# A change to a kernel

A Trainium2 kernel in Tile for eight cores. Each change is traced through the code before it is run; then its result is given, and at the end why.

## The inputs

From the reference program:

~~~python
kernel_name = 'mk_decoder_postln_d1_seqx_r8_6158b8'
~~~

The reference program's inputs, by name, type and shape, before any split over the cores:

~~~text
x: bfloat16 [32, 64, 128]
ctx_1024: bfloat16 [32, 64, 128]
L0_attn_in_proj_w: bfloat16 [384, 128]
L0_attn_in_proj_b: bfloat16 [384]
L0_attn_out_proj_w: bfloat16 [128, 128]
L0_attn_out_proj_b: bfloat16 [128]
L0_xattn_Wq: bfloat16 [128, 128]
L0_xattn_bq: bfloat16 [128]
L0_xattn_Wk: bfloat16 [128, 128]
L0_xattn_bk: bfloat16 [128]
L0_xattn_Wv: bfloat16 [128, 128]
L0_xattn_bv: bfloat16 [128]
L0_xattn_Wo: bfloat16 [128, 128]
L0_xattn_bo: bfloat16 [128]
L0_ffn_sW1: bfloat16 [1, 128, 512]
L0_ffn_sb1: bfloat16 [1, 512]
L0_ffn_sW2: bfloat16 [1, 512, 128]
L0_ffn_sb2: bfloat16 [1, 128]
L0_ffn_rW1: bfloat16 [15, 128, 256]
L0_ffn_rb1: bfloat16 [15, 256]
L0_ffn_rW2: bfloat16 [15, 256, 128]
L0_ffn_rb2: bfloat16 [15, 128]
L0_ffn_gW: bfloat16 [128, 15]
L0_ffn_gb: bfloat16 [15]
~~~

## The kernel

This version passes the check below. Lines that stand in the diff are not repeated here, as marked.

~~~python
from concourse import mybir
import numpy as np
import ml_dtypes
AF = mybir.ActivationFunctionType
ALU = mybir.AluOpType
AX = mybir.AxisListType
BF = mybir.dt.bfloat16
F32 = mybir.dt.float32
EPS = 1e-5
def input_shard_spec():
    ax = ("core_a", "core_b", "hbm")
    return {"x": (None, ax, None), "ctx_1024": (ax, None, None)}
# ... lines 13 to 411 stand in the diff
~~~

## The check

Each version is built for the chip and then run in the instruction-level simulator with its race detector on. The run must end, and the outputs must be finite and agree with the reference within bounds. A version can fail by a data race, a semaphore race, a deadlock, NaN or inf, wrong values, a read of memory that it has not written, or a refusal by the build. The simulator fills memory that was never written with NaN and refuses most reads of bytes that still belong to an earlier tile. Tile gives a tile its slot at its first write; tiles of one tag take their slots in the order in which the code first writes them, while other ready work may be reordered; a deadlock over slots is found when the kernel is built.

## Change 1, to the kernel above

~~~diff
--- before.py
+++ after.py
@@ -13,399 +13,441 @@
 def _consts():
     p = np.arange(128)
     ident = np.eye(128)
-    negi = -np.eye(128)
     maskq = ((p[:, None] % 32) // 8 == np.arange(4)[None, :]).astype(np.float64)
-    selq = (p[:, None] % 32 == np.arange(32)[None, :]).astype(np.float64)
-    mask2 = (p[:, None] // 32 == np.arange(4)[None, :]).astype(np.float64)
     sel = np.zeros((128, 8, 32))
     for g in range(4):
         for b in range(8):
             sel[32 * g + b, b, :] = -1.0
-    parts = [ident, negi, maskq, selq, mask2, sel.reshape(128, 256), 2.0 * ident]
+    res = np.eye(128)
+    res[0:127, 127] = -1.0
+    res[127, :] = 0.0
+    parts = [ident, maskq, -ident, sel.reshape(128, 256), res, 2.0 * res]
     return np.concatenate(parts, axis=1).astype(ml_dtypes.bfloat16)
 def kernel(tc, ins, outs):
+    with tc.manual_schedule():
+        _body(tc, ins, outs)
+def _body(tc, ins, outs):
     nc = tc.nc
     out = outs[0]
-    MM = nc.tensor.matmul
+    V, A, G, SP = nc.vector, nc.scalar, nc.gpsimd, nc.sync
     def mm(o, l, r, start=True, stop=True, tp=None):
-        return MM(o, lhsT=l, rhs=r, start=start, stop=stop, skip_group_check=True, tile_position=tp)
-    cnp = _consts()
-    cd = nc.inline_tensor(cnp, name="kconsts")
+        return nc.tensor.matmul(o, lhsT=l, rhs=r, start=start, stop=stop, skip_group_check=True, tile_position=tp)
+    T = nc.tensor.transpose
+    cd = nc.inline_tensor(_consts(), name="kconsts")
     with tc.sbuf_pool(name="sb", bufs=1) as pool, tc.psum_pool(name="ps", bufs=1) as pp:
         def sb(name, shape, dt=BF):
             return pool.tile(shape, dt, name=name)
         def ps(name, shape, bank, dt=F32):
             return pp.tile(shape, dt, name=name, offset=2048 * bank)
-        nc.scalar.preload_act_table_set("natural_log_exp_and_others")
         xs = sb("xs", [128, 2, 128])
         xv = ins["x"].rearrange("s (t b) e -> t b s e", t=2)
-        for t in range(2):
-            nc.sync.dma_start(out=xs[:, t, :], in_=xv[t])
-        ct = sb("ct", [128, cnp.shape[1]])
-        nc.scalar.dma_start(out=ct[:], in_=cd[:, :])
+        ct = sb("ct", [128, 516])
         ws = sb("ws", [128, 3, 128])
-        nc.sync.dma_start(out=ws[:], in_=ins["L0_attn_in_proj_w"].rearrange("(k p) i -> p k i", p=128))
         inb = sb("inb", [1, 384])
-        nc.scalar.dma_start(out=inb[:], in_=ins["L0_attn_in_proj_b"][:].unsqueeze(0))
         cs = sb("cs", [128, 2, 128])
-        nc.sync.dma_start(out=cs[:], in_=ins["ctx_1024"].rearrange("n t e -> (n t) e").rearrange("(t p) e -> p t e", p=128))
         wos = sb("wos", [128, 128])
-        nc.sync.dma_start(out=wos[:], in_=ins["L0_attn_out_proj_w"][:, :])
+        wx = sb("wx", [128, 2, 128])
+        NW = 512 + 3840
+        W = sb("W", [128, NW + 144])
+        Wb = sb("Wb", [128, NW + 144])
+        bxt = sb("bxt", [16, 2, 4, 32])
+        wop = sb("wop", [128, 4, 128])
+        res = sb("res", [128, 2, 128])
         ob = sb("ob", [1, 128])
-        nc.gpsimd.dma_start(out=ob[:], in_=ins["L0_attn_out_proj_b"][:].unsqueeze(0))
-        wx = sb("wx", [128, 3, 128])
-        for i, k in enumerate(("q", "k", "v")):
-            nc.sync.dma_start(out=wx[:, i, :], in_=ins["L0_xattn_W" + k][:, :])
-        bxt = sb("bxt", [16, 3, 4, 32])
-        nc.vector.memset(bxt[:], 0.0)
-        for i, k in enumerate(("q", "k", "v")):
+        rb2 = sb("rb2", [15, 128])
+        w2s = sb("w2s", [128, 4, 128])
+        w2r = sb("w2r", [128, 15, 2, 128])
+        A.dma_start(out=ct[:], in_=cd[:, 0:516])
+        for t in range(2):
+            SP.dma_start(out=xs[:, t, :], in_=xv[t])
+        A.dma_start(out=inb[:], in_=ins["L0_attn_in_proj_b"][:].unsqueeze(0))
+        A.preload_act_table_set("natural_log_exp_and_others")
+        SP.dma_start(out=ws[:], in_=ins["L0_attn_in_proj_w"].rearrange("(k p) i -> p k i", p=128))
+        SP.dma_start(out=wos[:], in_=ins["L0_attn_out_proj_w"][:, :])
+        SP.dma_start(out=cs[:], in_=ins["ctx_1024"].rearrange("n t e -> (n t) e").rearrange("(t p) e -> p t e", p=128))
+        for i, k in enumerate(("k", "v")):
+            SP.dma_start(out=wx[:, i, :], in_=ins["L0_xattn_W" + k][:, :])
+        SP.dma_start(out=W[0:127, NW + 16:NW + 144], in_=ins["L0_xattn_Wq"][0:127, :])
+        SP.dma_start(out=Wb[0:127, NW + 16:NW + 144], in_=ins["L0_xattn_Wq"][127:128, :].to_broadcast([127, 128]))
+        SP.dma_start(out=W[0:127, 0:512], in_=ins["L0_ffn_sW1"][0, 0:127, :])
+        SP.dma_start(out=Wb[0:127, 0:512], in_=ins["L0_ffn_sW1"][0, 127:128, :].to_broadcast([127, 512]))
+        for e0, e1 in ((0, 7), (7, 15)):
+            c = slice(512 + 256 * e0, 512 + 256 * e1)
+            n = e1 - e0
+            SP.dma_start(out=W[0:127, c].rearrange("d (e f) -> d e f", e=n),
+                         in_=ins["L0_ffn_rW1"][e0:e1, 0:127, :].rearrange("e d f -> d e f"))
+            SP.dma_start(out=Wb[0:127, c].rearrange("d (e f) -> d e f", e=n),
+                         in_=ins["L0_ffn_rW1"][e0:e1, 127:128, :].rearrange("e d f -> d e f").to_broadcast([127, n, 256]))
+        SP.dma_start(out=w2s[:], in_=ins["L0_ffn_sW2"][0].rearrange("(p k) d -> p k d", k=4))
+        SP.dma_start(out=w2r[:], in_=ins["L0_ffn_rW2"].rearrange("e (p j) d -> p e j d", j=2))
+        ones = sb("ones", [1, 256])
+        V.memset(ones[:], 1.0)
+        epst = sb("epst", [128, 1], F32)
+        V.memset(epst[:], EPS)
+        nm = sb("nm", [128, 4, 32])
+        V.memset(nm[:], 0.0)
+        vX = sb("vX", [128, 2, 4, 4, 9])
+        V.memset(vX[:, :, :, :, 8:9], 1.0)
+        x1n = sb("x1n", [128, 2, 128])
+        V.memset(x1n[:, :, 127:128], 1.0)
+        x2n = [sb(f"x2n{p}", [128, 128]) for p in range(2)]
+        for p in range(2):
+            V.memset(x2n[p][:, 127:128], 1.0)
+        V.memset(bxt[:], 0.0)
+        G.memset(wop[:], 0.0)
+        G.dma_start(out=ob[:], in_=ins["L0_attn_out_proj_b"][:].unsqueeze(0))
+        G.dma_start(out=W[127:128, NW + 16:NW + 144], in_=ins["L0_xattn_bq"][:].unsqueeze(0))
+        for i, k in enumerate(("k", "v")):
             src = ins["L0_xattn_b" + k].rearrange("(c d) -> c d", d=8)
-            nc.gpsimd.dma_start(out=bxt[:, i, :, 0:8], in_=src.unsqueeze(1).to_broadcast([16, 4, 8]))
-        wop = sb("wop", [128, 4, 128])
-        nc.gpsimd.memset(wop[:], 0.0)
+            G.dma_start(out=bxt[:, i, :, 0:8], in_=src.unsqueeze(1).to_broadcast([16, 4, 8]))
+        G.dma_start(out=res[0:127], in_=cd[0:127, 516:772].rearrange("p (a c) -> p a c", a=2))
+        G.dma_start(out=res[127:128, 0, :], in_=ins["L0_xattn_bo"][:].unsqueeze(0))
+        G.dma_start(out=res[127:128, 1, :], in_=ins["L0_ffn_sb2"][:, :])
         wo4 = ins["L0_xattn_Wo"].rearrange("(g c d) e -> g d c e", g=4, c=4)
         for g in range(4):
-            nc.gpsimd.dma_start(out=wop[32 * g:32 * g + 8, :, :], in_=wo4[g])
-        xbo = sb("xbo", [1, 128])
-        nc.gpsimd.dma_start(out=xbo[:], in_=ins["L0_xattn_bo"][:].unsqueeze(0))
-        gw = sb("gw", [128, 15])
-        nc.gpsimd.dma_start(out=gw[:], in_=ins["L0_ffn_gW"][:, :])
-        gb = sb("gb", [1, 15])
-        nc.gpsimd.dma_start(out=gb[:], in_=ins["L0_ffn_gb"][:].unsqueeze(0))
-        sb1 = sb("sb1", [1, 512])
-        nc.gpsimd.dma_start(out=sb1[:], in_=ins["L0_ffn_sb1"][:, :])
-        rb1 = sb("rb1", [1, 15 * 256])
-        nc.gpsimd.dma_start(out=rb1[:], in_=ins["L0_ffn_rb1"].rearrange("e f -> (e f)").unsqueeze(0))
-        sb2 = sb("sb2", [1, 128])
-        nc.gpsimd.dma_start(out=sb2[:], in_=ins["L0_ffn_sb2"][:, :])
-        rb2 = sb("rb2", [15, 128])
-        nc.gpsimd.dma_start(out=rb2[:], in_=ins["L0_ffn_rb2"][:, :])
-        w1s = sb("w1s", [128, 512])
-        nc.sync.dma_start(out=w1s[:], in_=ins["L0_ffn_sW1"][0])
-        w1r = sb("w1r", [128, 15, 256])
-        w2s = sb("w2s", [128, 4, 128])
-        w2r = sb("w2r", [128, 15, 2, 128])
-        nc.sync.dma_start(out=w1r[:], in_=ins["L0_ffn_rW1"].rearrange("e d f -> d e f"))
-        nc.sync.dma_start(out=w2s[:], in_=ins["L0_ffn_sW2"][0].rearrange("(p k) d -> p k d", k=4))
-        nc.sync.dma_start(out=w2r[:], in_=ins["L0_ffn_rW2"].rearrange("e (p j) d -> p e j d", j=2))
+            G.dma_start(out=wop[32 * g:32 * g + 8, :, :], in_=wo4[g])
+        G.dma_start(out=W[0:127, NW:NW + 15], in_=ins["L0_ffn_gW"][0:127, :])
+        G.dma_start(out=Wb[0:127, NW:NW + 15], in_=ins["L0_ffn_gW"][127:128, :].to_broadcast([127, 15]))
+        G.dma_start(out=W[127:128, NW:NW + 15], in_=ins["L0_ffn_gb"][:].unsqueeze(0))
+        G.dma_start(out=W[127:128, 0:512], in_=ins["L0_ffn_sb1"][:, :])
+        G.dma_start(out=W[127:128, 512:NW], in_=ins["L0_ffn_rb1"].rearrange("e f -> (e f)").unsqueeze(0))
+        G.dma_start(out=rb2[:], in_=ins["L0_ffn_rb2"][:, :])
+        def fold(a, b):
+            V.tensor_tensor(W[0:127, a:b], W[0:127, a:b], Wb[0:127, a:b], ALU.subtract)
         ident = ct[:, 0:128]
-        negi = ct[:, 128:256]
-        maskq = ct[:, 256:260]
-        selq = ct[:, 260:292]
-        mask2 = ct[:, 292:296]
-        sel = ct[:, 296:552]
-        ident2 = ct[:, 552:680]
-        ones = sb("ones", [1, 512])
-        nc.vector.memset(ones[:], 1.0)
+        maskq = ct[:, 128:132]
+        negi = ct[:, 132:260]
+        sel = ct[:, 260:516]
         maskf = sb("maskf", [128, 4], F32)
-        nc.vector.tensor_copy(maskf[:], maskq)
-        epst = sb("epst", [128, 1], F32)
-        nc.vector.memset(epst[:], EPS)
-        mhalf = sb("mhalf", [128, 1], F32)
-        nc.vector.memset(mhalf[:], -0.5)
-        pxT = ps("pxT", [128, 256], 4, BF)
-        for t in range(2):
-            nc.tensor.transpose(pxT[:, 128 * t:128 * t + 128], xs[:, t, :], ident)
+        V.tensor_copy(maskf[:], maskq)
         xT = sb("xT", [128, 256])
-        nc.vector.tensor_copy(xT[:], pxT[:])
-        pwT = ps("pwT", [128, 3, 128], 5, BF)
-        for k in range(3):
-            nc.tensor.transpose(pwT[:, k, :], ws[:, k, :], ident)
+        for t in range(2):
+            pxT = ps(f"pxT{t}", [128, 128], 4 if t == 0 else 2, BF)
+            T(pxT[:], xs[:, t, :], ident)
+            V.tensor_copy(xT[:, 128 * t:128 * t + 128], pxT[:])
+        pwT = ps("pwT", [128, 2, 128], 5, BF)
+        pwV = ps("pwV", [128, 128], 3, BF)
+        for k in range(2):
+            T(pwT[:, k, :], ws[:, k, :], ident)
+        T(pwV[:], ws[:, 2, :], ident)
         wT = sb("wT", [128, 3, 128])
-        nc.scalar.copy(wT[:], pwT[:])
+        A.copy(wT[:, 0:2], pwT[:])
+        V.tensor_copy(wT[:, 2], pwV[:])
         pQ = ps("pQ", [128, 256], 6)
-        mm(pQ[:], wT[:, 0, :], xT[:], stop=False)
-        mm(pQ[:], inb[:, 0:128], ones[:, 0:256], start=False)
         pK = ps("pK", [128, 256], 7)
-        mm(pK[:], wT[:, 1, :], xT[:], stop=False)
-        mm(pK[:], inb[:, 128:256], ones[:, 0:256], start=False)
         pV = ps("pV", [128, 2, 128], 4)
+        mm(pQ[:], inb[:, 0:128], ones[:, 0:256], stop=False)
+        mm(pK[:], inb[:, 128:256], ones[:, 0:256], stop=False)
+        mm(pQ[:], wT[:, 0, :], xT[:], start=False)
+        mm(pK[:], wT[:, 1, :], xT[:], start=False)
         for bh in range(2):
-            mm(pV[:, bh, :], xT[:, 128 * bh:128 * bh + 128], wT[:, 2, :], start=(bh == 0), stop=False)
-            mm(pV[:, bh, :], ones[:, 0:128], inb[:, 256:384], start=False)
+            mm(pV[:, bh, :], ones[:, 0:128], inb[:, 256:384], start=(bh == 0), stop=False)
+        for bh in range(2):
+            mm(pV[:, bh, :], xT[:, 128 * bh:128 * bh + 128], wT[:, 2, :], start=False)
         kT = sb("kT", [128, 8, 32])
-        nc.scalar.copy(kT[:].rearrange("p b s -> p (b s)"), pK[:])
         qbd = sb("qbd", [128, 8, 4, 32])
-        nc.vector.tensor_tensor(
-            qbd[:, :, 0:2].rearrange("p b h s -> p h b s"),
-            pQ[:].rearrange("p (b s) -> p b s", b=8).unsqueeze(1).to_broadcast([128, 2, 8, 32]),
-            maskq[:, 0:2].unsqueeze(2).unsqueeze(3).to_broadcast([128, 2, 8, 32]), ALU.mult)
+        pQv = pQ[:].rearrange("p (b s) -> p b s", b=8)
+        V.tensor_tensor(qbd[:, :, 0:2].rearrange("p b h s -> p h b s"), pQv.unsqueeze(1).to_broadcast([128, 2, 8, 32]),
+                        maskq[:, 0:2].unsqueeze(2).unsqueeze(3).to_broadcast([128, 2, 8, 32]), ALU.mult)
         for h in (2, 3):
-            nc.scalar.activation(qbd[:, :, h], pQ[:].rearrange("p (b s) -> p b s", b=8), AF.Copy, scale=maskf[:, h:h + 1])
-        vX = sb("vX", [128, 2, 4, 33])
-        nc.gpsimd.memset(vX[:, :, :, 32:33], 1.0)
-        nc.vector.tensor_copy(vX[:, :, :, 0:32], pV[:].rearrange("p a (h c) -> p a h c", h=4))
-        S1 = ps("S1", [128, 4, 512], 0)
+            A.activation(qbd[:, :, h], pQv, AF.Copy, scale=maskf[:, h:h + 1])
+        A.copy(kT[:].rearrange("p b s -> p (b s)"), pK[:])
+        wop_perm = sb("wosp", [128, 4, 4, 8])
+        G.tensor_copy(wop_perm[:], wos[:].rearrange("o (hq h d) -> o h hq d", hq=4, h=4))
+        pcT = ps("pcT", [128, 256], 3, BF)
+        for t in range(2):
+            T(pcT[:, 128 * t:128 * t + 128], cs[:, t, :], ident)
+        cT = sb("cT", [128, 256])
+        V.tensor_copy(cT[:], pcT[:])
+        V.tensor_copy(vX[:, :, :, :, 0:8], pV[:].rearrange("p a (q h d) -> p a q h d", q=4, h=4))
+        S1a = ps("S1a", [128, 4, 512], 0)
         for hq in range(4):
             r = slice(32 * hq, 32 * hq + 32)
             for b in range(8):
-                mm(S1[:, hq, 32 * b:32 * b + 32], qbd[r, b].rearrange("p h s -> p (h s)"), kT[r, b, :], tp=(32 * hq, 0))
-        nm = sb("nm", [128, 4, 32])
-        nc.gpsimd.memset(nm[:], 0.0)
+                mm(S1a[:, hq, 32 * b:32 * b + 32], qbd[r, b].rearrange("p h s -> p (h s)"), kT[r, b, :], tp=(32 * hq, 0))
+        poW = ps("poW", [128, 128], 5, BF)
+        T(poW[:], wop_perm[:].rearrange("o h q d -> o (h q d)"), ident)
+        owT = sb("owT", [128, 128])
+        A.copy(owT[:], poW[:])
+        S1b = ps("S1b", [128, 4, 512], 4)
+        for hq in range(4):
+            r = slice(32 * hq, 32 * hq + 32)
+            for bh in range(2):
+                for b4 in range(4):
+                    b = 4 * bh + b4
+                    mm(S1b[32 * b4:32 * b4 + 32, hq, 128 * bh:128 * bh + 128], kT[r, b, :],
+                       qbd[r, b].rearrange("p h s -> p (h s)"), start=(bh == 0), stop=False, tp=(32 * hq, 32 * b4))
         for a in range(2):
-            nc.vector.tensor_reduce(
-                nm[:, 2 * a:2 * a + 2, 0:8],
-                S1[:, 2 * a:2 * a + 2, 0:256].rearrange("p q (b k) -> p q b k", k=32), AX.X, ALU.max)
-        pnT = ps("pnT", [128, 128], 5, BF)
-        nc.tensor.transpose(pnT[:], nm[:].rearrange("p q b -> p (q b)"), ident)
+            V.tensor_reduce(nm[:, 2 * a:2 * a + 2, 0:8],
+                            S1a[:, 2 * a:2 * a + 2, 0:256].rearrange("p q (b k) -> p q b k", k=32), AX.X, ALU.max)
+        pnT = ps("pnT", [128, 128], 0, BF)
+        T(pnT[:], nm[:].rearrange("p q b -> p (q b)"), ident)
         nmT = sb("nmT", [128, 128])
-        nc.vector.tensor_copy(nmT[:], pnT[:])
+        V.tensor_copy(nmT[:], pnT[:])
         pT = sb("pT", [128, 4, 256])
         for hq in range(4):
             r = slice(32 * hq, 32 * hq + 32)
             for bh in range(2):
                 for b4 in range(4):
                     b = 4 * bh + b4
-                    mm(S1[32 * b4:32 * b4 + 32, hq, 256 + 128 * bh:384 + 128 * bh], kT[r, b, :],
-                       qbd[r, b].rearrange("p h s -> p (h s)"), start=(bh == 0), stop=False, tp=(32 * hq, 32 * b4))
-            for bh in range(2):
-                for b4 in range(4):
-                    b = 4 * bh + b4
-                    mm(S1[32 * b4:32 * b4 + 32, hq, 256 + 128 * bh:384 + 128 * bh], sel[r, 32 * b:32 * b + 32],
+                    mm(S1b[32 * b4:32 * b4 + 32, hq, 128 * bh:128 * bh + 128], sel[r, 32 * b:32 * b + 32],
                        nmT[r, :], start=False, tp=(32 * hq, 32 * b4))
         for a in range(2):
-            nc.scalar.activation(pT[:, 2 * a:2 * a + 2, :], S1[:, 2 * a:2 * a + 2, 256:512], AF.Exp, scale=8.0 ** -0.5)
-        A1 = ps("A1", [128, 4, 512], 4)
-        for b4 in range(4):
-            r = slice(32 * b4, 32 * b4 + 32)
+            A.activation(pT[:, 2 * a:2 * a + 2, :], S1b[:, 2 * a:2 * a + 2, 0:256], AF.Exp, scale=8.0 ** -0.5)
+        fold(NW + 16, NW + 144)
+        fold(0, 2304)
+        A1 = ps("A1", [128, 4, 512], 0)
+        for hq in range(4):
             for bh in range(2):
-                for hq in range(4):
-                    o = (bh * 4 + hq) * 33
-                    mm(A1[:, b4, o:o + 33], pT[r, hq, 128 * bh:128 * bh + 128], vX[r, bh, hq, :], tp=(32 * b4, 0))
-        Av = A1[:, :, 0:264].rearrange("p b (g c) -> p b g c", c=33)
+                o = (bh * 4 + hq) * 9
+                for h in range(4):
+                    for b4 in range(4):
+                        r = slice(32 * b4, 32 * b4 + 32)
+                        mm(A1[32 * h:32 * h + 32, b4, o:o + 9], pT[r, hq, 128 * bh + 32 * h:128 * bh + 32 * h + 32],
+                           vX[r, bh, hq, h, :], tp=(32 * b4, 32 * h))
+        pY = [ps(f"pY{t}", [128, 128], 4 + t) for t in range(2)]
+        for t in range(2):
+            mm(pY[t][:], xT[:, 128 * t:128 * t + 128], ident, stop=False)
+            mm(pY[t][:], ones[:, 0:128], ob[:], start=False, stop=False)
+        Av = A1[:, :, 0:72].rearrange("p b (t q c) -> p b t q c", t=2, q=4)
         rc = sb("rc", [128, 4, 8], F32)
-        nc.vector.reciprocal(rc[:], Av[:, :, :, 32])
-        rm = sb("rm", [128, 32, 4], F32)
-        nc.vector.tensor_tensor(rm[:], rc[:].rearrange("p b g -> p (b g)").unsqueeze(2).to_broadcast([128, 32, 4]),
-                                mask2.unsqueeze(1).to_broadcast([128, 32, 4]), ALU.mult)
-        om = sb("om", [128, 4, 8, 4, 8])
-        pO = ps("pO", [128, 8, 32], 0)
-        for b4 in range(4):
-            nc.vector.tensor_tensor(om[:, b4], Av[:, b4, :, 0:32].rearrange("p g (h d) -> p g h d", h=4),
-                                    rm[:, 8 * b4:8 * b4 + 8, :].unsqueeze(3).to_broadcast([128, 8, 4, 8]), ALU.mult)
-            for bh in range(2):
-                mm(pO[:, 4 * bh + b4, :], om[:, b4, 4 * bh:4 * bh + 4].rearrange("p g h d -> p (g h d)"), selq,
-                   start=(b4 == 0 and bh == 0))
-        oT = sb("oT", [128, 256])
-        nc.scalar.copy(oT[:], pO[:].rearrange("p b s -> p (b s)"))
-        poW = ps("poW", [128, 128], 3, BF)
-        nc.tensor.transpose(poW[:], wos[:], ident)
-        owT = sb("owT", [128, 128])
-        nc.scalar.copy(owT[:], poW[:])
-        def layernorm(y, T, dst, st_name, on_act=False):
-            st = sb(st_name + "s", [128, T, 6], F32)
-            mv = sb(st_name + "m", [128, T, 2], F32)
-            for t in range(T):
-                nc.vector.bn_stats(st[:, t, :], y[t])
-                nc.vector.bn_aggr(mv[:, t, :], st[:, t, :])
-            rs = sb(st_name + "r", [128, T], F32)
-            if on_act:
-                nc.scalar.activation(rs[:], mv[:, :, 1], AF.Ln, bias=epst[:])
-                nc.scalar.activation(rs[:], rs[:], AF.Exp, scale=-0.5)
-            else:
-                ve = sb(st_name + "v", [128, T], F32)
-                nc.vector.tensor_scalar(ve[:], mv[:, :, 1], EPS, None, ALU.add)
-                nc.gpsimd.tensor_tensor(rs[:], ve[:], mhalf[:].to_broadcast([128, T]), ALU.pow)
-            for t in range(T):
-                nc.vector.tensor_scalar(dst[t], y[t], mv[:, t, 0:1], rs[:, t:t + 1], ALU.subtract, ALU.mult)
-        pY = ps("pY", [128, 2, 128], 1)
-        for t in range(2):
-            mm(pY[:, t, :], xT[:, 128 * t:128 * t + 128], ident, start=(t == 0), stop=False)
-            mm(pY[:, t, :], ones[:, 0:128], ob[:], start=False, stop=False)
-        for t in range(2):
-            mm(pY[:, t, :], oT[:, 128 * t:128 * t + 128], owT[:], start=False)
-        x1n = sb("x1n", [128, 2, 128])
-        layernorm([pY[:, 0, :], pY[:, 1, :]], 2, [x1n[:, 0, :], x1n[:, 1, :]], "l1", on_act=True)
-        px1 = ps("px1", [128, 256], 2, BF)
-        for t in range(2):
-            nc.tensor.transpose(px1[:, 128 * t:128 * t + 128], x1n[:, t, :], ident)
+        V.reciprocal(rc[:], Av[:, :, :, :, 8].rearrange("p b t q -> p b (t q)"))
+        om = sb("om", [128, 2, 4, 4, 8])
+        oT = sb("oT", [128, 2, 128])
+        for t in range(2):
+            V.tensor_tensor(om[:, t], Av[:, :, t, :, 0:8],
+                            rc[:, :, 4 * t:4 * t + 4].unsqueeze(3).to_broadcast([128, 4, 4, 8]), ALU.mult)
+            V.transpose(oT[:, t, :], om[:, t].rearrange("p b q d -> p (b q d)"))
+            mm(pY[t][:], oT[:, t, :], owT[:], start=False)
+        def heads8(pt, wsrc, src, bias=None):
+            if bias is not None:
+                for k in range(2):
+                    mm(pt[:, 8 * k:8 * k + 8, :], bias, ct[0:16, 8 * k:8 * k + 8].unsqueeze(2).to_broadcast([16, 8, 64]), stop=False)
+            for c in range(16):
+                for j in range(4):
+                    mm(pt[32 * j:32 * j + 8, c, :], wsrc[:, 8 * c:8 * c + 8], src(j),
+                       start=(bias is None and c % 8 == 0), tp=(0, 32 * j))
+        cTv = cT[:].rearrange("e (n hh j r) -> e n hh j r", n=4, hh=4, j=4)
+        csrc = lambda j: cTv[:, :, :, j, :].rearrange("e n hh r -> e (n hh) r")
+        pKx = ps("pKx", [128, 16, 64], 0)
+        heads8(pKx, wx[:, 0], csrc, bxt[:, 0].rearrange("c j d -> c (j d)"))
+        st = sb("l1s", [128, 2, 6], F32)
+        mv = sb("l1m", [128, 2, 2], F32)
+        rs = sb("l1r", [128, 2], F32)
+        for t in range(2):
+            V.bn_stats(st[:, t, :], pY[t][:])
+            V.bn_aggr(mv[:, t, :], st[:, t, :])
+            A.activation(rs[:, t:t + 1], mv[:, t, 1:2], AF.Ln, bias=epst[:])
+            A.activation(rs[:, t:t + 1], rs[:, t:t + 1], AF.Exp, scale=-0.5)
         x1s = sb("x1s", [128, 256])
-        nc.vector.tensor_copy(x1s[:].rearrange("p (s b) -> p s b", b=8), px1[:].rearrange("p (b s) -> p s b", b=8))
+        x1sv = x1s[:].rearrange("e (s b) -> e b s", b=8)
+        px1 = [ps(f"px1{t}", [128, 128], 6 + t, BF) for t in range(2)]
+        for t in range(2):
+            V.tensor_scalar(x1n[:, t, 0:127], pY[t][:, 0:127], mv[:, t, 0:1], rs[:, t:t + 1], ALU.subtract, ALU.mult)
+            T(px1[t][:], x1n[:, t, :], ident)
+            cp = A.copy if t == 0 else V.tensor_copy
+            cp(x1sv[:, 4 * t:4 * t + 4, :], px1[t][:].rearrange("e (b s) -> e b s", b=4))
         x1r = sb("x1r", [128, 8, 32])
         with tc.collective(replica_groups=[list(range(8))], shared_outs=[x1r[:]], sems=1) as cc:
             cc.remote_dma_broadcast_einops(x1r[:], x1s[:], remote_sem=cc.sems[0], rearrange="R p (S c) -> S p R c")
             cc.wait_inc(cc.sems[0], 16, acquire=[x1r[:]])
-        pcT = ps("pcT", [128, 256], 3, BF)
-        for t in range(2):
-            nc.tensor.transpose(pcT[:, 128 * t:128 * t + 128], cs[:, t, :], ident)
-        cT = sb("cT", [128, 256])
-        nc.vector.tensor_copy(cT[:], pcT[:])
-        def heads8(i, pt, src):
-            for k in range(2):
-                mm(pt[:, 8 * k:8 * k + 8, :], bxt[:, i].rearrange("c j d -> c (j d)"),
-                   ct[0:16, 8 * k:8 * k + 8].unsqueeze(2).to_broadcast([16, 8, 64]), stop=False)
-            for c in range(16):
-                for j in range(4):
-                    mm(pt[32 * j:32 * j + 8, c, :], wx[:, i, 8 * c:8 * c + 8], src(j), start=False, tp=(0, 32 * j))
-        def evac2(dst, src):
-            d = dst[:].rearrange("p g c r -> p c g r")
-            s = src[:].rearrange("p c (g r) -> p c g r", r=4)
-            nc.scalar.copy(d[:, 0:8], s[:, 0:8])
-            nc.vector.tensor_copy(d[:, 8:16], s[:, 8:16])
-        cTv = cT[:].rearrange("e (n hh j r) -> e n hh j r", n=4, hh=4, j=4)
-        pKx = ps("pKx", [128, 16, 64], 4)
-        heads8(1, pKx, lambda j: cTv[:, :, :, j, :].rearrange("e n hh r -> e (n hh) r"))
+        pVx = ps("pVx", [128, 16, 64], 2)
+        heads8(pVx, wx[:, 1], csrc, bxt[:, 1].rearrange("c j d -> c (j d)"))
+        def pm(t):
+            return t.rearrange("p c (g r) -> p c g r", r=4)
         kx = sb("kx", [128, 16, 16, 4])
-        evac2(kx, pKx)
-        pVx = ps("pVx", [128, 16, 64], 6)
-        heads8(2, pVx, lambda j: cTv[:, :, :, j, :].rearrange("e n hh r -> e (n hh) r"))
         v8 = sb("v8", [128, 16, 16, 4])
-        evac2(v8, pVx)
-        pVT = ps("pVT", [128, 2, 4, 128], 4, BF)
+        qx = sb("qx", [128, 16, 16, 4])
+        A.copy(kx[:].rearrange("p g c r -> p c g r"), pm(pKx[:]))
+        A.copy(v8[:].rearrange("p g c r -> p c g r"), pm(pVx[:]))
+        fold(2304, NW + 15)
+        x1tok = sb("x1tok", [128, 4, 8, 8])
+        G.tensor_copy(x1tok[:], x1r[:].rearrange("e R (n b) -> e n R b", n=4))
+        x1v = x1r[:].rearrange("e (hh jl) (n jh r) -> e hh jl n jh r", jl=2, n=4, jh=2)
+        pQx = ps("pQx", [128, 16, 64], 4)
+        heads8(pQx, W[:, NW + 16:NW + 144], lambda j: x1v[:, :, j // 2, :, j % 2, :].rearrange("e hh n r -> e n hh r"))
+        pVT = ps("pVT", [128, 2, 4, 128], 7, BF)
         for n in range(4):
             p, n2 = n // 2, n % 2
             for hh in range(4):
-                nc.tensor.transpose(pVT[64 * n2:64 * n2 + 64, p, hh, :], v8[:, 4 * n + hh].rearrange("p c r -> p (c r)"), ident)
+                T(pVT[64 * n2:64 * n2 + 64, p, hh, :], v8[:, 4 * n + hh].rearrange("p c r -> p (c r)"), ident)
+        qd = qx[:].rearrange("p g c r -> p c g r")
+        A.copy(qd[:, :, 0:8], pm(pQx[:])[:, :, 0:8])
+        V.tensor_copy(qd[:, :, 8:16], pm(pQx[:])[:, :, 8:16])
         vx = sb("vx", [128, 2, 4, 4, 32])
-        nc.vector.tensor_copy(vx[:].rearrange("p a h j d -> p a h (j d)"), pVT[:])
-        x1v = x1r[:].rearrange("e (hh jl) (n jh r) -> e hh jl n jh r", jl=2, n=4, jh=2)
-        pQx = ps("pQx", [128, 16, 64], 4)
-        heads8(0, pQx, lambda j: x1v[:, :, j // 2, :, j % 2, :].rearrange("e hh n r -> e n hh r"))
-        qx = sb("qx", [128, 16, 16, 4])
-        evac2(qx, pQx)
-        S2 = ps("S2", [128, 4, 2, 4, 64], 0)
+        A.copy(vx[:].rearrange("p a h j d -> p a h (j d)"), pVT[:])
         kxv = kx[:].rearrange("p (n hh) c r -> p n hh (c r)", n=4)
         qxv = qx[:].rearrange("p (n hh) c r -> p n hh (c r)", n=4)
+        S2 = [ps(f"S2{p}", [128, 4, 512], 4 * p) for p in range(2)]
+        S2v = [S2[p][:, :, 0:256].rearrange("p j (h t) -> p j h t", h=4) for p in range(2)]
+        E = [sb(f"E{p}", [128, 4, 4, 64]) for p in range(2)]
+        En = [sb(f"En{p}", [128, 4, 4, 64]) for p in range(2)]
+        mx = sb("mx", [128, 2, 64])
+        lnd = sb("lnd", [128, 2, 64], F32)
+        rcx = sb("rcx", [128, 2, 64])
         for p in range(2):
             for n2 in range(2):
                 n = 2 * p + n2
                 for hh in range(4):
                     for j in range(4):
                         r = slice(32 * j, 32 * j + 8)
-                        mm(S2[64 * n2:64 * n2 + 64, j, p, hh, :], kxv[r, n, hh], qxv[r, n, hh],
-                           start=(p == 0 and hh == 0), stop=False, tp=(32 * j, 64 * n2))
-        mx = sb("mx", [128, 2, 64])
-        E = sb("E", [128, 4, 2, 4, 64])
-        En = sb("En", [128, 4, 2, 4, 64])
-        lnd = sb("lnd", [128, 2, 64], F32)
-        rcx = sb("rcx", [128, 2, 64])
-        for p in range(2):
-            nc.vector.tensor_reduce(mx[:, p, :], S2[:, :, p].rearrange("p j h t -> p t j h"), AX.XY, ALU.max)
+                        mm(S2v[p][64 * n2:64 * n2 + 64, j, hh, :], kxv[r, n, hh], qxv[r, n, hh],
+                           start=(hh == 0), stop=False, tp=(32 * j, 64 * n2))
+        for p in range(2):
+            V.tensor_reduce(mx[:, p, :], S2v[p].rearrange("p j h t -> p t j h"), AX.XY, ALU.max)
             for j in range(4):
-                mm(S2[:, j, p], negi, mx[:, p, :].unsqueeze(1).to_broadcast([128, 4, 64]), start=False)
-            nc.scalar.activation(E[:, :, p].rearrange("p j h t -> p j (h t)"),
-                                 S2[:, :, p].rearrange("p j h t -> p j (h t)"), AF.Exp, scale=128.0 ** -0.5)
-        pD = ps("pD", [128, 2, 64], 4)
-        for p in range(2):
+                mm(S2v[p][:, j], negi, mx[:, p, :].unsqueeze(1).to_broadcast([128, 4, 64]), start=False)
+            A.activation(E[p][:].rearrange("p j h t -> p j (h t)"), S2[p][:, :, 0:256], AF.Exp, scale=128.0 ** -0.5)
+        for p in range(2):
+            pD = ps(f"pD{p}", [128, 64], 4 * p)
             for i in range(16):
-                mm(pD[:, p, :], ident, E[:, i // 4, p, i % 4, :], start=(i == 0), stop=(i == 15))
-            nc.scalar.activation(lnd[:, p, :], pD[:, p, :], AF.Ln)
-            nc.scalar.activation(rcx[:, p, :], lnd[:, p, :], AF.Exp, scale=-1.0)
-            nc.vector.tensor_tensor(En[:, :, p], E[:, :, p],
-                                    rcx[:, p, :].unsqueeze(1).unsqueeze(1).to_broadcast([128, 4, 4, 64]), ALU.mult)
-        A2 = ps("A2", [128, 2, 2, 256], 6)
+                mm(pD[:], ident, E[p][:, i // 4, i % 4, :], start=(i == 0), stop=(i == 15))
+            A.activation(lnd[:, p, :], pD[:], AF.Ln)
+            A.activation(rcx[:, p, :], lnd[:, p, :], AF.Exp, scale=-1.0)
+            V.tensor_tensor(En[p][:], E[p][:], rcx[:, p, :].unsqueeze(1).unsqueeze(1).to_broadcast([128, 4, 4, 64]), ALU.mult)
+        A.preload_act_table_set("gelu_and_others")
         obx = sb("obx", [128, 2, 4, 2, 16, 4])
-        x1tok = sb("x1tok", [128, 4, 8, 8])
-        nc.gpsimd.tensor_copy(x1tok[:], x1r[:].rearrange("e R (n b) -> e n R b", n=4))
-        x2T = []
+        A2 = [ps(f"A2{p}", [128, 2, 512], 4 * p + 1) for p in range(2)]
+        py = [ps(f"py{p}", [128, 128], 4 * p + 3) for p in range(2)]
         for p in range(2):
             for h in range(16):
                 j, hh = h % 4, h // 4
                 for n2 in range(2):
                     r = slice(64 * n2, 64 * n2 + 64)
                     for g in range(4):
-                        mm(A2[32 * g:32 * g + 32, n2, p, 16 * h:16 * h + 16], vx[r, p, hh, j, :],
-                           En[r, j, p, hh, 16 * g:16 * g + 16], tp=(64 * n2, 32 * g))
-            for n2, eng in ((0, nc.scalar.copy), (1, nc.vector.tensor_copy)):
+                        mm(A2[p][32 * g:32 * g + 32, n2, 16 * h:16 * h + 16], vx[r, p, hh, j, :],
+                           En[p][r, j, hh, 16 * g:16 * g + 16], tp=(64 * n2, 32 * g))
+            mm(py[p][:], x1tok[:, 2 * p:2 * p + 2].rearrange("e n R b -> e (n R b)"), res[:, 0, :], stop=False)
+            for n2, eng in ((0, A.copy), (1, V.tensor_copy)):
                 eng(obx[:, p, :, n2].rearrange("q c h r -> q h c r"),
-                    A2[:, n2, p, :].rearrange("q (h c r) -> q h c r", h=16, c=4))
-            py = ps(f"py{p}", [128, 128], 5)
-            mm(py[:], x1tok[:, 2 * p:2 * p + 2].rearrange("e n R b -> e (n R b)"), ident, stop=False)
-            mm(py[:], ones[:, 0:128], xbo[:], start=False, stop=False)
+                    A2[p][:, n2, 0:256].rearrange("q (h c r) -> q h c r", h=16, c=4))
+        mvs = {}
+        def ln_stats(name, y):
+            s_ = sb(name + "s", [128, 6], F32)
+            m_ = sb(name + "m", [128, 2], F32)
+            r_ = sb(name + "r", [128, 1], F32)
+            V.bn_stats(s_[:], y)
+            V.bn_aggr(m_[:], s_[:])
+            G.tensor_scalar(r_[:], m_[:, 1:2], EPS, -0.5, ALU.add, ALU.pow)
+            mvs[name] = (m_, r_)
+        def ln_apply(name, dst, y):
+            m_, r_ = mvs[name]
+            V.tensor_scalar(dst, y, m_[:, 0:1], r_[:], ALU.subtract, ALU.mult)
+        for p in range(2):
             for c in range(4):
-                mm(py[:], obx[:, p, c].rearrange("q n h r -> q (n h r)"), wop[:, c, :], start=False, stop=(c == 3))
-            x2n = sb(f"x2n{p}", [128, 128])
-            layernorm([py[:]], 1, [x2n[:]], f"l2{p}")
-            px2 = ps(f"px2{p}", [128, 128], 4, BF)
-            nc.tensor.transpose(px2[:], x2n[:], ident)
-            x2 = sb(f"x2T{p}", [128, 128])
-            nc.vector.tensor_copy(x2[:], px2[:])
-            x2T.append(x2)
-        every = sb("every", [128, 8, 2, 128])
-        w1sv = w1s[:].rearrange("d (p k) -> d k p", k=4)
-        sb1v = sb1[:].rearrange("o (p k) -> o k p", k=4)
-        w1rv = w1r[:].rearrange("d e (p j) -> d e j p", j=2)
-        rb1v = rb1[:].rearrange("o (e p j) -> o e j p", e=15, j=2)
+                mm(py[p][:], obx[:, p, c].rearrange("q n h r -> q (n h r)"), wop[:, c, :], start=False, stop=(c == 3))
+            ln_stats(f"l2{p}", py[p][:])
+        x2T = [sb(f"x2T{p}", [128, 128]) for p in range(2)]
+        def x2_finish(p):
+            ln_apply(f"l2{p}", x2n[p][:, 0:127], py[p][:, 0:127])
+            px2 = ps(f"px2{p}", [128, 128], 4 * p, BF)
+            T(px2[:], x2n[p][:], ident)
+            V.tensor_copy(x2T[p][:], px2[:])
+        gate = [sb(f"gate{p}", [128, 16], F32) for p in range(2)]
+        gT = [sb(f"gT{p}", [15, 128]) for p in range(2)]
+        def router(p):
+            pl = ps(f"pl{p}", [128, 16], 4)
+            mm(pl[:, 0:15], x2T[p][:], W[:, NW:NW + 15])
+            m8 = sb(f"m8{p}", [128, 8], F32)
+            V.max(m8[:], pl[:, 0:15])
+            nm8 = sb(f"nm8{p}", [128, 1], F32)
+            V.tensor_scalar(nm8[:], m8[:, 0:1], -0.5, None, ALU.mult)
+            msk = sb(f"msk{p}", [128, 15], F32)
+            V.tensor_scalar(msk[:], pl[:, 0:15], m8[:, 2:3], None, ALU.is_ge)
+            th = sb(f"th{p}", [128, 15], F32)
+            A.activation(th[:], pl[:, 0:15], AF.Tanh, bias=nm8[:], scale=0.5)
+            den = sb(f"den{p}", [128, 15], F32)
+            V.tensor_scalar(den[:], th[:], -1.0, 1.0, ALU.mult, ALU.add)
+            V.reciprocal(den[:], den[:])
+            ex = sb(f"ex{p}", [128, 15], F32)
+            V.scalar_tensor_tensor(ex[:], th[:], 1.0, den[:], ALU.add, ALU.mult)
+            sm = sb(f"sm{p}", [128, 1], F32)
+            V.tensor_reduce(sm[:], ex[:], AX.X, ALU.add)
+            V.reciprocal(sm[:], sm[:])
+            V.scalar_tensor_tensor(gate[p][:, 0:15], ex[:], sm[:], msk[:], ALU.mult, ALU.mult)
+            gbf = sb(f"gbf{p}", [128, 15])
+            V.tensor_copy(gbf[:], gate[p][:, 0:15])
+            return gbf
+        def gate_T(p, gbf):
+            pg = ps(f"pg{p}", [128, 128], 4, BF)
+            T(pg[0:15, :], gbf[:], ident)
+            V.tensor_copy(gT[p][:], pg[0:15, :])
+        w1sv = W[:, 0:512].rearrange("d (p k) -> d k p", k=4)
+        w1rv = W[:, 512:NW].rearrange("d (e p j) -> d e j p", e=15, j=2)
         groups = [[("s", k) for k in range(4)] + [("r", e, j) for e in (0, 1) for j in (0, 1)]]
         for e0 in (2, 6, 10, 14):
             groups.append([("r", e, j) for e in range(e0, min(e0 + 4, 15)) for j in (0, 1)])
-        hcount = 0
-        ycount = 0
-        ysend = []
-        for p in range(2):
-            x2 = x2T[p]
-            pl = ps(f"pl{p}", [128, 16], 4)
-            mm(pl[:, 0:15], x2[:], gw[:], stop=False)
-            mm(pl[:, 0:15], ones[:, 0:128], gb[:], start=False)
-            m8 = sb(f"m8{p}", [128, 8], F32)
-            nc.vector.max(m8[:], pl[:, 0:15])
-            nm8 = sb(f"nm8{p}", [128, 1], F32)
-            nc.vector.tensor_scalar(nm8[:], m8[:, 0:1], -0.5, None, ALU.mult)
-            th = sb(f"th{p}", [128, 15], F32)
-            nc.scalar.activation(th[:], pl[:, 0:15], AF.Tanh, bias=nm8[:], scale=0.5)
-            msk = sb(f"msk{p}", [128, 15], F32)
-            nc.vector.tensor_scalar(msk[:], pl[:, 0:15], m8[:, 2:3], None, ALU.is_ge)
-            den = sb(f"den{p}", [128, 15], F32)
-            nc.vector.tensor_scalar(den[:], th[:], -1.0, 1.0, ALU.mult, ALU.add)
-            nc.vector.reciprocal(den[:], den[:])
-            ex = sb(f"ex{p}", [128, 15], F32)
-            nc.vector.scalar_tensor_tensor(ex[:], th[:], 1.0, den[:], ALU.add, ALU.mult)
-            sm = sb(f"sm{p}", [128, 1], F32)
-            nc.vector.tensor_reduce(sm[:], ex[:], AX.X, ALU.add)
-            nc.vector.reciprocal(sm[:], sm[:])
-            gate = sb(f"gate{p}", [128, 16], F32)
-            nc.vector.scalar_tensor_tensor(gate[:, 0:15], ex[:], sm[:], msk[:], ALU.mult, ALU.mult)
-            gbf = sb(f"gbf{p}", [128, 15])
-            nc.vector.tensor_copy(gbf[:], gate[:, 0:15])
-            pg = ps(f"pg{p}", [128, 128], 4, BF)
-            nc.tensor.transpose(pg[0:15, :], gbf[:], ident)
-            gT = sb(f"gT{p}", [15, 128])
-            nc.vector.tensor_copy(gT[:], pg[0:15, :])
-            F = ps(f"F{p}", [128, 128], 5 - p)
-            first = True
-            for gi, grp in enumerate(groups):
-                n = len(grp)
-                H = ps(f"H{p}{gi}", [128, 8, 128], 2 * (hcount % 2))
-                hcount += 1
-                for i, ch in enumerate(grp):
-                    if ch[0] == "s":
-                        w, bb = w1sv[:, ch[1], :], sb1v[:, ch[1], :]
-                    else:
-                        w, bb = w1rv[:, ch[1], ch[2], :], rb1v[:, ch[1], ch[2], :]
-                    mm(H[:, i, :], bb, ones[:, 0:128], start=(i % 4 == 0), stop=False)
-                    mm(H[:, i, :], w, x2[:], start=False)
-                hb = sb(f"hb{p}{gi}", [128, 8, 128])
-                nc.scalar.activation(hb[:, 0:n, :], H[:, 0:n, :], AF.Gelu)
-                exps = []
-                for i, ch in enumerate(grp):
-                    if ch[0] == "s":
-                        mm(F[:], hb[:, i, :], w2s[:, ch[1], :], start=first, stop=False)
-                        first = False
-                    elif ch[2] == 0:
-                        exps.append((ch[1], i))
-                if gi == 0:
-                    mm(F[:], x2[:], ident2, start=False, stop=False)
-                    mm(F[:], ones[:, 0:128], sb2[:], start=False, stop=False)
-                    mm(F[:], gT[:], rb2[:], start=False, stop=False)
-                Y = ps(f"Y{p}{gi}", [128, 4, 128], 6 + ycount % 2)
-                ycount += 1
-                ne = len(exps)
-                for q, (e, i) in enumerate(exps):
-                    mm(Y[:, q, :], hb[:, i, :], w2r[:, e, 0, :], start=(q == 0), stop=False)
-                    mm(Y[:, q, :], hb[:, i + 1, :], w2r[:, e, 1, :], start=False)
-                yg = sb(f"yg{p}{gi}", [128, 4, 128])
-                e0 = exps[0][0]
-                nc.vector.tensor_tensor(yg[:, 0:ne, :], Y[:, 0:ne, :],
-                                        gate[:, e0:e0 + ne].unsqueeze(2).to_broadcast([128, ne, 128]), ALU.mult)
-                for q in range(ne):
-                    mm(F[:], ident, yg[:, q, :], start=False, stop=(gi == len(groups) - 1 and q == ne - 1))
+        NG = len(groups)
+        steps = [(p, g) for p in range(2) for g in range(NG)]
+        hbs, ygs = {}, {}
+        F = [None, None]
+        def up(i):
+            p, g = steps[i]
+            grp = groups[g]
+            H = ps(f"H{i}", [128, 8, 128], 2 * (i % 2))
+            for k, ch in enumerate(grp):
+                w = w1sv[:, ch[1], :] if ch[0] == "s" else w1rv[:, ch[1], ch[2], :]
+                mm(H[:, k, :], w, x2T[p][:], start=(k % 4 == 0))
+            hb = sb(f"hb{i}", [128, 8, 128])
+            A.activation(hb[:, 0:len(grp), :], H[:, 0:len(grp), :], AF.Gelu)
+            hbs[i] = hb
+        def down(i):
+            p, g = steps[i]
+            grp, hb = groups[g], hbs[i]
+            exps = [(ch[1], k) for k, ch in enumerate(grp) if ch[0] == "r" and ch[2] == 0]
+            ne = len(exps)
+            Y = ps(f"Y{i}", [128, 4, 128], 6 + i % 2)
+            for q, (e, k) in enumerate(exps):
+                mm(Y[:, q, :], hb[:, k, :], w2r[:, e, 0, :], start=(q == 0), stop=False)
+                mm(Y[:, q, :], hb[:, k + 1, :], w2r[:, e, 1, :], start=False)
+            if g == 0:
+                F[p] = ps(f"F{p}", [128, 128], 5 - p)
+                mm(F[p][:], x2T[p][:], res[:, 1, :], start=True, stop=False)
+                for k in range(4):
+                    mm(F[p][:], hb[:, k, :], w2s[:, k, :], start=False, stop=False)
+            yg = sb(f"yg{i}", [128, 4, 128])
+            e0 = exps[0][0]
+            V.tensor_tensor(yg[:, 0:ne, :], Y[:, 0:ne, :],
+                            gate[p][:, e0:e0 + ne].unsqueeze(2).to_broadcast([128, ne, 128]), ALU.mult)
+            ygs[i] = (yg, ne)
+        def acc(i):
+            p, g = steps[i]
+            yg, ne = ygs[i]
+            for q in range(ne):
+                mm(F[p][:], ident, yg[:, q, :], start=False)
+            if g == 1:
+                mm(F[p][:], gT[p][:], rb2[:], start=False)
+        every = [sb(f"every{p}", [64, 8, 256]) for p in range(2)]
+        ov = out.rearrange("(R p n) (u two) e -> p (n u) R (two e)", R=8, p=2, two=2)
+        def finish(p):
+            ln_stats(f"l3{p}", F[p][:])
             yo = sb(f"yo{p}", [128, 128])
-            layernorm([F[:]], 1, [yo[:]], f"l3{p}")
-            ysend.append(yo)
-        ov = out.rearrange("(R p n) t e -> p (n t) R e", R=8, p=2)
-        with tc.collective(replica_groups=[list(range(8))], shared_outs=[every[:]], sems=2) as cc:
-            for p in range(2):
-                cc.remote_dma_broadcast_einops(every[:, :, p, :], ysend[p][:], remote_sem=cc.sems[p], repeat="R p f -> S p R f")
-                cc.wait_inc(cc.sems[p], 16, acquire=[every[:, :, p, :]])
-            for p in range(2):
-                nc.sync.dma_start(out=ov[p], in_=every[:, :, p, :])
+            ln_apply(f"l3{p}", yo[:], F[p][:])
+            with tc.collective(replica_groups=[list(range(8))], shared_outs=[every[p][:]], sems=1) as cc:
+                cc.remote_dma_broadcast_einops(every[p][:], yo[:], remote_sem=cc.sems[0], repeat="R (p two) f -> S p R (two f)",
+                                               sizes={"two": 2})
+                cc.wait_inc(cc.sems[0], 16, acquire=[every[p][:]])
+                SP.dma_start(out=ov[p], in_=every[p][:])
+        gb_ = [None, None]
+        x2_finish(0)
+        up(0)
+        up(1)
+        gb_[0] = router(0)
+        x2_finish(1)
+        for i in range(2, len(steps) + 2):
+            if i == 2:
+                gate_T(0, gb_[0])
+            if i == 4:
+                gb_[1] = router(1)
+            if i == 5:
+                gate_T(1, gb_[1])
+            if i < len(steps):
+                up(i)
+            if 0 <= i - 1 < len(steps) and i >= 2:
+                if i == 2:
+                    down(0)
+                down(i - 1)
+            if 0 <= i - 2 < len(steps):
+                acc(i - 2)
+                if steps[i - 2][1] == NG - 1:
+                    finish(steps[i - 2][0])
~~~

### Trace

1. The diff in order.
 - `_consts`: parts become ident, maskq, -ident, sel, res, 2·res.
 - `kernel` wraps `_body` in `tc.manual_schedule()`.
 - Loads: new `W`, `Wb` (both [128, 4496]) and `res`. Biases go into row 127, with `fold` subtracting `Wb`.
 - Self-attention: S1 becomes S1a (banks 0-3) and S1b (banks 4-7). A1 is [.., 9] per head, `V.transpose` replaces selq, and pY is split over banks 4 and 5.
 - LN outputs get a ones column at 127.
 - Cross attention: `heads8` takes an optional bias, and pKx, pVx, pQx sit in banks 0-1, 2-3, 4-5. S2, E, En and A2 are split per p.
 - FFN: a pipeline of `up`, `down`, `acc`, with H in banks 0-3, Y in 6-7, F in 5 and 4.
 - Output: two collectives with `every0/1` [64, 8, 256].

2. Constants. The widths 128+4+128+256 give 516, equal to `ct`'s width, and the slices 0, 128, 132, 260 agree. `res` reads columns 516:772, which is 256 wide. Rows 0-126 come from `cd[0:127, 516:772]`, and row 127 from bo and sb2. All 128 rows have a writer.

3. Is the folded algebra right? LN has no affine part, so feature 127 equals minus the sum of the others. Then W[d]-W[127] for d<127, with bias in row 127 against a one, gives the same product. `V.memset(x1n[:, :, 127:128], 1.0)` supplies the one, and `x1n[:, t, 0:127]` leaves it alone. `res` column 127 is -1, which rebuilds the feature, and 2·res replaces `ident2`. The algebra holds apart from bf16 rounding.

4. Does `fold` touch an unwritten column? NW is 4352. The ranges are 4368-4496, 0-2304 and 2304-4367. Column 4367 has no writer and lies in none of them. The rW1 loads fill 512+0 to 2304 (7 experts) and 2304 to 4352 (8 experts). gW fills 4352-4366. Every folded byte in rows 0-126 of both tensors is loaded. Row 127 is written separately by the GpSimd DMAs.

5. Can the fixed program order deadlock on banks?
 - pxT0 (4), pV (4) and S1b (4-7) follow one another's reads: the vX copy, kT copy, qbd and owT copies all precede S1b.
 - pcT (3) is copied before S1a. pnT (0) comes after both reductions, and A1 (0-3) after the nmT copy.
 - pY (4, 5) is after Exp, pKx (0-1) after om, pQx (4-5) after x1n.
 - S2[0] follows the kx and v8 copies, and S2[1] follows the qx and vx copies.
 - pD0/pD1 come after both E activations.
 - H0 (0-1) comes after px20 and obx, H1 (2-3) after l20's apply.
 - At i=2: pg0 (4), Y0 (6), F0 (5), Y1 (7), whose py1 was read in `x2_finish(1)`. At i=6: F1 (4) after pg1's copy at i=5. At i=11: `finish(1)`.
 No tile is first written before the last use of its predecessor, so no cycle is seen.

6. Accumulation flags. S1b: `start=(bh == 0)` clears quadrant b4 of bank hq, the bh=1 block finds clear bits and overwrites, and the sel products then add. pV: bh=0 starts and bh=1 overwrites clear bits. F: one start in `down` for g=0, and no other tile lives in that bank meanwhile. H: `k % 4 == 0` starts once per bank of four 512-byte slices. These agree with the Trainium skill's PSUM page: a first matmul clears the bank over its quadrants.

7. A1 row tiles. Bank b4 is written only by tp row 32*b4, so two row tiles never meet in one bank. `V.transpose` flips 32×32 blocks: om[32h+s, b4, hq, d] becomes oT[32h+8hq+d, 32b4+s]. `wop_perm` orders the weights "h hq d", and its transpose has the same contraction order. The values agree.

8. `heads8` coverage, pKx and pVx first. With bias, `mm(pt[:, 8 * k:8 * k + 8, :], bias, ...)` has M=128 (c by (j, 32)). `bxt` is zeroed and only 0:8 is filled, so partitions 32j+8 to 32j+31 receive zeros. The later matmuls add to partitions 32j to 32j+7. Full-tile copies to kx and v8 therefore read written bytes.

9. Now pQx: `heads8(pQx, W[:, NW + 16:NW + 144], lambda j: ...)` passes no bias. The only writes are `mm(pt[32 * j:32 * j + 8, c, :], wsrc[:, 8 * c:8 * c + 8], src(j), ...)`.
 - c=0, j=0: partitions 0-7 of bank 4, start true.
 - c=7, j=2: partitions 64-71 of bank 4, start false.
 - c=15, j=3: partitions 96-103 of bank 5.
 M is 8 each time. Over all trips the written partitions are 0-7, 32-39, 64-71, 96-103. Does anything else write the other 96? The removed query-bias matmul (old `bxt[:, 0]`) did, with zeros; the new `bxt` has only k and v.

10. Who reads them? `A.copy(qd[:, :, 0:8], pm(pQx[:])[:, :, 0:8])` and `V.tensor_copy(qd[:, :, 8:16], pm(pQx[:])[:, :, 8:16])` cover all 128 partitions. Partitions 8-31 and their like are read out of pQx without any write. Their bytes are left from pY and S1b in banks 4-5. The Trainium skill's PSUM page says a matmul on part of a quadrant leaves the data of the inactive partitions untouched, even though the bits become set there. That does not make the bytes pQx's.

11. Does the later use matter? The S2 matmuls take `r = slice(32 * j, 32 * j + 8)` of qx, so the stale rows never reach a product, and wrong values or NaN in the output would not follow. The fault lies in the read itself, which the check refuses because those bytes still belong to an earlier tile.

12. Remaining places. A2 writes 32 rows in each of four quadrants, so obx reads full data. `pl[:, 0:15]`, `gate[:, 0:15]` and `pg[0:15, :]` stay inside what was written. `every` is 64 partitions by 8 by 256, matching `(n u) R (two e)`; the splitting of a partition dimension in the broadcast is a matter for the builder, whose code is not printed. The -0.5 `pow` now runs on GpSimd with SBUF operands only, where the earlier form did too.

13. Weighing: the pQx evacuation is certain on any schedule and comes before the FFN and the output collectives. The residual doubt is a builder refusal of the new broadcast form or of another new operand. The forecast is a refused read of bytes in pQx that no matmul wrote.

Verdict before the run: it reads memory that it has not written, or goes out of bounds (chance of passing: 7 in 100).

### Result

The version was refused by the build.

~~~text
AssertionError: tensor_scalar on nc.gpsimd: op0=add and op1=pow must each be one of bypass, add, subtract, mult, max, min, is_equal, is_gt, is_ge, is_le, is_lt, the Pool engine's TENSOR_SCALAR op set (neuron-cc: NCC_IXCG966 "Instruction engine check failed (Pool)"; a bit-vector op pair is a Vector-engine-only form there, NCC_IBIR766). not_equal and the bit-vector ops run on nc.vector.tensor_scalar; divide, pow, mod and abs_max on neither engine's tensor_scalar
~~~

## Trying a fix

The message refuses `tensor_scalar` on `nc.gpsimd` with op0=add and op1=pow; `pow` is in neither engine's tensor_scalar set. The only such line is in `ln_stats`: `G.tensor_scalar(r_[:], m_[:, 1:2], EPS, -0.5, ALU.add, ALU.pow)`. The change fused the old Vector add and the GpSimd `tensor_tensor` pow against `mhalf`, and dropped `mhalf`. A repair can return that accepted pair, which serves all four uses (l20, l21, l30, l31). Steps 9 and 10 name a separate fault that the refusal precedes: `pQx` has matmul writes on 4 times 8 partitions, yet its copies read 128. Dropping the zero query bias exposed this. One memset of `pQx` before `heads8` gives the other 96 partitions a writer and keeps the folded bias.

~~~diff
--- before.py
+++ after.py
@@ -85,4 +85,6 @@
         epst = sb("epst", [128, 1], F32)
         V.memset(epst[:], EPS)
+        mhalf = sb("mhalf", [128, 1], F32)
+        V.memset(mhalf[:], -0.5)
         nm = sb("nm", [128, 4, 32])
         V.memset(nm[:], 0.0)
@@ -266,4 +268,5 @@
         x1v = x1r[:].rearrange("e (hh jl) (n jh r) -> e hh jl n jh r", jl=2, n=4, jh=2)
         pQx = ps("pQx", [128, 16, 64], 4)
+        V.memset(pQx[:], 0.0)
         heads8(pQx, W[:, NW + 16:NW + 144], lambda j: x1v[:, :, j // 2, :, j % 2, :].rearrange("e hh n r -> e n hh r"))
         pVT = ps("pVT", [128, 2, 4, 128], 7, BF)
@@ -329,5 +332,7 @@
             V.bn_stats(s_[:], y)
             V.bn_aggr(m_[:], s_[:])
-            G.tensor_scalar(r_[:], m_[:, 1:2], EPS, -0.5, ALU.add, ALU.pow)
+            v_ = sb(name + "v", [128, 1], F32)
+            V.tensor_scalar(v_[:], m_[:, 1:2], EPS, None, ALU.add)
+            G.tensor_tensor(r_[:], v_[:], mhalf[:], ALU.pow)
             mvs[name] = (m_, r_)
         def ln_apply(name, dst, y):
~~~

The add and pow return to forms that the passing kernel already builds, and `mhalf` plus four small tiles cost a few bytes. The memset follows the last reads of `pY` in Vector order; each quadrant's first `start` matmul then clears the bits, so later columns overwrite the zeros. The remaining risk is a fault further on, chiefly the output broadcast that splits the source partitions by two, or a new operand form the builder refuses. Chance of passing: 66 in 100.

The patched version passed the check.

The run confirms that the restored pair builds and that the whole patched version passes; it was not run on a chip. The pair cures the fault for the check and gives up only the one-instruction form. The `pQx` memset was not tested alone, so "a separate fault" is not proven. Nor was the dropped operand a "zero query bias": the removed matmul wrote `L0_xattn_bq` to 8 of every 32 partitions and zeros to the other 24, and the bias itself now comes from row 127 of `W`. It adds a Vector write of all 128 partitions ahead of the query matmuls, which must wait for it. The printed code shows no other Pool `pow` to mend.

## Why change 1 failed

Each op of a fused instruction must belong to the set that this instruction form allows on its engine; the builder's assertion is the source of that rule. It stops the version while the kernel is being built, before anything is simulated. Before the change the two ops stood in separate instructions: the addition in a Vector `tensor_scalar` with `None` as its second scalar and no second op, and the power in a Pool `tensor_tensor`.

On a chip. The build refuses this version, so no program exists and nothing reaches a chip.

The trace in hindsight. Step 12 went wrong: "The -0.5 `pow` now runs on GpSimd with SBUF operands only, where the earlier form did too." It checked engine and memory, and assumed that an op accepted in one instruction is accepted in another. Setting the deleted line beside the new one would have exposed a form that nothing printed supported.

Step 13 ranked the `pQx` read first. Steps 9 and 10 read the accesses correctly: the query matmuls write 8 of every 32 partitions and the copies read all 128. Step 10 is wrong on one point: `S1b`, `pY` and the tiles before them write only the first 1024 bytes per partition of banks 4 and 5, so the upper half of those unwritten rows holds nothing left from them.

Whether the simulator refuses that read, as step 11 says, was not shown by any run. The build stopped the failing version earlier, and the patched version writes all of `pQx` first. Even if the fault is real, it would show only in simulation, after every builder check.

To carry over. When two instructions are fused into one `tensor_scalar`, check each op against the set which that instruction form allows on that engine; a `pow` accepted in a Pool `tensor_tensor` is no evidence for `tensor_scalar`. Rank a suspected build refusal ahead of a fault that only simulation can meet.
